# A change to a kernel

A Trainium2 kernel in raw Bass. Each change is traced through the code before it is run; then its result is given, and at the end why.

## The inputs

From the reference program:

~~~python
kernel_name = 'mk_decoder_postln_d2_seqx_r8_83b1b7'
~~~

The reference program's inputs, by name, type and shape:

~~~text
x: float32 [8, 128, 512]
ctx_4096: float32 [8, 128, 512]
L0_attn_Wq: float32 [512, 512]
L0_attn_bq: float32 [512]
L0_attn_Wk: float32 [512, 512]
L0_attn_bk: float32 [512]
L0_attn_Wv: float32 [512, 512]
L0_attn_bv: float32 [512]
L0_attn_Wo: float32 [512, 512]
L0_attn_bo: float32 [512]
L0_ffn_base_W: float32 [512, 512]
L0_ffn_gate_W: float32 [28, 512]
L0_ffn_lora_A: float32 [28, 8, 512]
L0_ffn_lora_B: float32 [28, 512, 8]
L1_attn_Wqkv: float32 [1536, 512]
L1_attn_q_ln_w: float32 [512]
L1_attn_q_ln_b: float32 [512]
L1_attn_k_ln_w: float32 [512]
L1_attn_k_ln_b: float32 [512]
L1_attn_Wout: float32 [512, 512]
L1_xattn_Wq: float32 [1536, 512]
L1_xattn_Wk: float32 [384, 512]
L1_xattn_Wv: float32 [384, 512]
L1_xattn_Wo: float32 [512, 1536]
L1_ffn_A: float32 [8, 16, 512]
L1_ffn_B: float32 [8, 512, 16]
L1_ffn_Wr: float32 [8, 512]
L1_ffn_br: float32 [8]
~~~

## The kernel

This version passes the check below. Parts that the changes do not touch are left out, as marked.

~~~python
from contextlib import ExitStack
import numpy as np
import concourse.bass as bass
from concourse import mybir
F32 = mybir.dt.float32
F32R = mybir.dt.float32r
BF16 = mybir.dt.bfloat16
ALU = mybir.AluOpType
ACT = mybir.ActivationFunctionType
AX = mybir.AxisListType.X
P = 128
B, L, D = 8, 128, 512
KT = D // P
SLOTS = 2
TRIPS = B // SLOTS
LAYERS = 6
H, HD = 32, 16
HT = P // HD
PAD = 2 * HD
GROUPS = P // PAD
STEPS = 4
LAG = 5
FIRST, LAST = -2 * STEPS, STEPS * B + 11
RING = 3
# ... lines 25 to 31 stand in the diff
GH = NE // 2
LH, LR = 8, 16
EPS = 1e-5
# ... lines 35 to 37 left out
TANK = 4096
PIECE = 512
def shape_constants():
# ... lines 41 to 69 left out
    row = np.arange(P) % PAD
    scale, shift = np.zeros((P, 4)), np.zeros((P, 4))
# ... lines 72 to 76 left out
    head = HT * np.arange(KT)[None, None, :] + 2 * np.arange(GROUPS)[None, :, None] + np.arange(2)[:, None, None]
# ... lines 78 to 92 left out
def nth(trip, per_trip, j, before=0):
    return trip * per_trip + (j + before)
def decoder(nc, a, out):
    A0, AC, MOE, A1, XA, FF = range(LAYERS)
    NORMED_BY_ACT = (MOE,)
    es = ExitStack()
    with es:
        place = [ARENA]
        def sb(name, shape, dt=F32):
            at = place[0]
            place[0] += -(-(2 if dt == BF16 else 4) * int(np.prod(shape[1:])) // 32) * 32
            assert place[0] <= ARENA_END, (name, place[0])
            return nc.alloc_sbuf_tensor_at(name, shape, dt, offset=at)
        def sem(name):
            return es.enter_context(nc.semaphore(name))
        def per_slot(name):
            return [sem(f"{name}{s}") for s in range(SLOTS)]
        both = range(SLOTS)
        NG = NE + NE * ER
        NX, NKV = XH * XD, XKV * XD
        NXO = NX // P
        NL = LH * LR + LH
        WORDS = 32832
        wr = sb("wr", [P, WORDS], F32R)
        def region(at, k, n, parts=P):
            hi = wr[0:parts, at:at + k * n].rearrange("p (k n) -> p k n", k=k)
            lo = wr[0:parts, at + k * n:at + 2 * k * n].rearrange("p (k n) -> p k n", k=k)
# ... lines 120 to 128 left out
        NXG = XG * XD
        AT_XK = HIGH
        AT_XQ = AT_XK + 2 * KT * NKV
        AT_AL = AT_XQ + XKV * 2 * KT * NXG
        AT_XV = LOW
        AT_XO = AT_XV + 2 * KT * NKV
        AT_BL = AT_XO + 2 * NXO * D
# ... lines 136 to 140 left out
        w_xq = [region(AT_XQ + g * 2 * KT * NXG, KT, NXG) for g in range(XKV)]
        w_xk = region(AT_XK, KT, NKV)
        w_xv, w_xo = region(AT_XV, KT, NKV), region(AT_XO, NXO, D)
# ... lines 144 to 153 left out
        qk_scale, qk_shift = [sb(f"qk_{n}", [P, 2, 2, KT]) for n in ("scale", "shift")]
# ... lines 155 to 157 left out
        half = sb("half", [P, 2])
        scratch = sb("scratch", [P, H])
        x_all = sb("x_all", [P, B, D])
# ... lines 161 to 167 stand in the diff
        qk = [early(f"qk{i}", [P, 4, KT, P], SPARE + i * 16 * P) for i in range(RING)]
        first_rows = qk[1][:, 0, :, :]
        pT = [early(f"pT{e}", [P, GROUPS, KT * P], SPARE + (RING + e) * 16 * P) for e in range(2)]
        at_hT = place[0]
        hTh = sb("hTh", [P, KT, SLOTS, 2, P], F32R)
# ... lines 173 to 179 stand in the diff
        lag_bank = [r_bank] * (B - 1) + [m_bank]
        corr_bank = [m_bank[1]] + [t_bank[b % 2] for b in range(1, B)]
        def xb(trip, s):
            return x_all[:, trip * SLOTS + s, :]
        def view(s, at, n, parts=P):
            return tank[s][0:parts, at:at + n]
        vv = [view(0, H * PAD * i, H * PAD) for i in range(2)]
# ... lines 187 to 203 left out
        spec = [[view(1 - r, D * i, D) for i in range(4)] for r in range(2)]
# ... lines 205 to 207 left out
        pr = [[view(1 - b % 2, 2048 + 512 * i, 512) for i in range(2)] for b in range(B)]
        pr[1] = sums_of[0][0:2]
        lagv = [view(1 - s, 3072, 512) for s in both]
# ... lines 211 to 227 stand in the diff
        def xq_of(trip, g):
# ... lines 229 to 237 stand in the diff
        def bank_of_xv(trip, s, n):
            return bank[1][0] if (trip, s, n) == (0, 1, 0) else bank[s][3]
# ... lines 240 to 258 left out
        xT_hi = per_slot("xT_hi")
# ... lines 260 to 325 left out
        ff_var = sem("ff_var")
        ff_rstd = sem("ff_rstd")
# ... lines 328 to 344 stand in the diff
        first_normed = sem("first_normed")
        xpT_psum = per_slot("xpT_psum")
        xpT_ready = per_slot("xpT_ready")
        xo_psum = per_slot("xo_psum")
        xo_hi = per_slot("xo_hi")
        xo_ready = per_slot("xo_ready")
# ... lines 351 to 364 left out
        NEGMAX, ROWMAX, ROWSUM = slice(32, 64), slice(64, 96), slice(96, 128)
        LAGNEG, LAGSUM = slice(128, 132), slice(132, 136)
        TOP2 = slice(136, 144)
        ONE_A, ONE_B, ONE_C = slice(144, 145), slice(145, 146), slice(146, 147)
# ... lines 369 to 372 left out
        def seq(trip, y, j=1):
            return nth(trip, 1, j, {A0: 0, MOE: 1, A1: 2, XA: 3}[y] * TRIPS)
        def branched(trip, y, j=1):
            return nth(trip, 1, j, {MOE: 0, XA: 1}[y] * TRIPS)
        def turned(trip, y):
            if y == MOE:
                return trip + 1
            if y == XA:
                return TRIPS + max(1, 2 * trip)
            return TRIPS + 2 * trip + (3 if trip + 1 < TRIPS else 2)
# ... lines 383 to 391 left out
        def heads_of(c):
            first = c * CH // HT * HT + c % (HT // CH)
# ... lines 394 to 468 left out
        def row_of(trip, s, per=1, j=1):
# ... lines 470 to 472 left out
        def f32(ap):
            return ap.bitcast(F32)
        def tiles(ap, k=KT):
            return ap.rearrange("p (k t) -> p k t", k=k)
# ... lines 477 to 488 left out
        def all_tiles(name, at, k, n, parts=P):
# ... lines 490 to 505 left out
            return tile_of("w_xk", AT_XK, NKV, trip) + columns_of_xq(0)[trip:trip + 1]
        def pieces_from_A1():
            xo = all_tiles("w_xo", AT_XO, NXO, D)
            n = NXG // P
            return (all_tiles("w_xv", AT_XV, KT, NKV) + columns_of_xq(1) + xo[0:n] + columns_of_xq(2) + xo[n:2 * n]
                    + columns_of_xq(3) + xo[2 * n:]
                    + [(a["w_al"].rearrange("p k n -> p (k n)"), KT * NL, P, AT_AL, KT * NL)] + all_tiles("w_bl", AT_BL, 1, D))
# ... lines 513 to 522 left out
        def _(sp):
            def row(src, b):
# ... lines 525 to 645 left out
        def _(pe):
            mm = nc.tensor.matmul
            def mm3(dst, lhs, rhs, start, stop):
                mm(dst, lhs[1], rhs[0], start=start, stop=False)
                mm(dst, lhs[0], rhs[1], start=False, stop=False)
                return mm(dst, lhs[0], rhs[0], start=False, stop=stop)
# ... lines 652 to 743 left out
            def hide_later(banks, turned_over):
                for n in range(2):
                    for g in range(GROUPS):
                        rows = (g + 2 * turned_over + n) % GROUPS
                        at, of = slice(g * PAD, (g + 1) * PAD), slice(rows * PAD, (rows + 1) * PAD)
                        ins = mm(tiles(banks[n][:, :])[at, :, at], ident16[of, of],
                                 causal16[of, turned_over, :].unsqueeze(1).broadcast_to([PAD, KT, PAD]), start=False, stop=True,
                                 skip_group_check=True)
                return ins
            def scores(l, i):
# ... lines 754 to 771 left out
                for m in range(KT):
                    at = slice(m * P, (m + 1) * P)
                    if scored(i):
                        for n in range(2):
                            g = slice((2 * rows + n) * PAD, (2 * rows + n + 1) * PAD)
                            ins = mm(s_bank[n][:, at], qk[b % RING][g, e, m, :], qk[b % RING][g, 2 + e, m, :], start=m == 0, stop=True,
                                     skip_group_check=True)
                    if scored(j):
                        for n in range(2):
                            g = slice((2 * rows_c + n) * PAD, (2 * rows_c + n + 1) * PAD)
                            ins = mm(t_bank[n][:, at], qk[c % RING][g, 2 + f, m, :], qk[c % RING][g, f, m, :], start=m == 0, stop=True,
                                     skip_group_check=True)
# ... lines 784 to 936 left out
            def cross_keys(trip):
                for s in both:
                    pe.wait_ge(cT_ready[s], one_of(trip))
                if trip == 0:
                    pe.wait_ge(branch_added, batch(1, B - 2))
                    pe.wait_ge(xq_ready, 1)
                    pe.wait_ge(xv_ready[1], 1)
                for i in KEY_TILES:
                    for k in range(KT):
                        ins = mm3(bank[i % 2][i // 2][:, :], pair(w_xk, ALL, k, slice(i * P, (i + 1) * P)),
                                  (hTh[:, k].rearrange("p s h t -> p (s h t)"), hTl[:, k].rearrange("p s h t -> p (s h t)")),
                                  k == 0, k == KT - 1)
                    ins.then_inc(xk_psum, 1)
# ... lines 950 to 964 left out
            def cross_q(trip, g, tiles_of_q=range(XG - 1)):
                for j in tiles_of_q:
                    if j == 0:
                        for s in both:
                            pe.wait_ge(xT_ready[s], halved_x(trip, XA))
                        pe.wait_ge(xq_ready, nth(trip, XKV, g))
                        if trip > 1 and g == 0:
# ... lines 972 to 1016 stand in the diff
                pe.wait_ge(w_split, FREE + PIECES_XO[g] + XG * XD // P)
                n = XG * XD // P
                for m in range(n):
                    ins = mm3(bank[s][3][:, :], (hTh[:, m, s, 0, :], hTl[:, m, s, 0, :]), pair(w_xo, ALL, g * n + m),
                              g == 0 and m == 0, g == XKV - 1 and m == n - 1)
                if g == XKV - 1:
                    ins.then_inc(branch_psum[s], 1)
            def routes_and_low(trip, s):
                pe.wait_ge(xT_hi[s], turned(trip, FF))
                if trip == 0:
                    pe.wait_ge(raw_loaded[0], loaded_piece(PIECES_REST, 0, 0, PIECES_XV))
                for k in range(KT):
                    ins = mm(ff_bank(trip, s)[:, 0:NL], plain_hT[:, k, s, 1, :], w_al[:, k, :], start=k == 0, stop=k == KT - 1)
                ins.then_inc(mix_psum, 1)
            def low_to_rank(trip, s):
                pe.wait_ge(mixed_ready, mix(trip, s, FF))
                nc.tensor.transpose(ff_bank(trip, s)[:, 0:P], low[s], ident[:, :]).then_inc(mixedT_psum, 1)
            def heads_out(trip, s):
# ... lines 1035 to 1037 left out
                mm(ff_bank(trip, s)[:, :], plain_hT[:, KT - 1, s, 0, :], w_bl, start=True, stop=True).then_inc(ff_psum, 1)
            def each(step, trip, *args):
                for s in both:
                    step(trip, s, *args)
# ... lines 1042 to 1158 left out
            for trip in range(TRIPS):
# ... lines 1160 to 1162 left out
                    each(cross_kept_values, trip, 0)
                cross_keys(trip)
                if behind:
# ... lines 1166 to 1172 stand in the diff
                        each(routes_and_low, trip - 1)
                    if g > 0:
                        each(cross_out, trip, g - 1)
                    if g + 2 == XKV and behind:
                        pe.wait_ge(xq_ready, nth(trip, XKV, XKV))
                        each(x_to_features, trip - 1, FF, 2)
# ... lines 1179 to 1199 left out
        def _(act):
            av = nc.scalar.activation
            copy = nc.scalar.copy
            def xT_split(trip, s, y, b):
                act.wait_ge(xT_psum[s], turned(trip, y))
                copy(hTh[:, :, s, 1, :], tiles(bank[s][b][:, :])).then_inc(xT_hi[s], 1)
            def xT_copied(trip, s, b):
                act.wait_ge(xT_psum[s], turned(trip, FF))
                copy(plain_hT[:, :, s, 1, :], tiles(bank[s][b][:, :])).then_inc(xT_hi[s], 1)
            def norm_x(trip, s):
                act.wait_ge(ln_rstd[s], normed(trip, MOE, 2))
                av(xb(trip, s), xb(trip, s), ACT.Identity, bias=st[s][:, SHIFT], scale=st[s][:, RSTD]).then_inc(x_ready[s], 1)
            def last_rows(b):
                s = b % 2
                act.wait_ge(ln_rstd[s], 2)
                av(x_all[:, b, :], x_all[:, b, :], ACT.Identity, bias=st[s][:, SHIFT], scale=st[s][:, RSTD]).then_inc(x_ready[s], 1)
            def split_hi(pieces, p, trip, per_trip, done):
                src, hi, _ = halves(pieces, p)
                act.wait_ge(raw_loaded[p % 2], loaded_piece(p, trip, per_trip, done))
                copy(hi, src).then_inc(w_hi, 1)
            def close_layer(trip):
                each(norm_x, trip)
            def x_rows_split(l, b):
                if l == 0:
                    act.wait_ge(xt_loaded[b % SLOTS], 16 * (b // SLOTS + 1))
# ... lines 1225 to 1252 left out
            def qk_split(l, i, b, parts=range(2)):
# ... lines 1254 to 1257 left out
                for e in parts:
                    for m in range(KT):
                        ins = av(qk[b % RING][:, 2 * i + e, m, :], m_bank[u % 2][:, m * P:(m + 1) * P], ACT.Identity,
                                 bias=qk_shift[:, i, e, m:m + 1], scale=qk_scale[:, i, e, m:m + 1])
# ... lines 1262 to 1346 left out
            def lag_exp(b):
# ... lines 1348 to 1351 left out
                for m in range(KT):
                    ins = av(corr_bank[b][:, m * P:(m + 1) * P], corr_bank[b][:, m * P:(m + 1) * P], ACT.Exp,
                             bias=st[b % 2][:, LAGNEG.start + m:LAGNEG.start + m + 1], scale=1.0)
                ins.then_inc(lagexp_ready, 1)
            def lag_weights(b):
                act.wait_ge(lagsum_ready, b + 1)
                for m in range(KT):
                    at = slice(m * P, (m + 1) * P)
                    ins = av(lage[b % 2][:, at], lage[b % 2][:, at], ACT.Copy,
                             scale=st[b % 2][:, LAGSUM.start + m:LAGSUM.start + m + 1])
                ins.then_inc(lagw_ready, 1)
            def lag_weightsT(b):
                act.wait_ge(lagwT_psum, b + 1)
                copy(lagv[b % 2], lag_bank[b][1][:, :]).then_inc(lagwT_ready, 1)
            def lag_spectrum(b):
                for i in range(2):
# ... lines 1368 to 1370 left out
                    copy(lagf[i][:, :], lag_bank[b][i][:, :]).then_inc(lagf_ready, 1)
            def norm_mixture(b):
                s = b % 2
                act.wait_ge(mixture_rstd, 2 * b + 2)
                av(x_all[:, b, :], x_all[:, b, :], ACT.Identity, bias=st[s][:, LAGSHIFT], scale=st[s][:, LAGRSTD]).then_inc(mixture_ready, 1)
# ... lines 1376 to 1400 left out
            def gated_split(trip, s):
                act.wait_ge(mixedT_psum, mix(trip, s, MOE))
                copy(hTh[0:GH * ER, 0:2, s, 0, :], tiles(bank[s][2][0:GH * ER, 0:2 * P], 2)).then_inc(inner_hi[s], 1)
            def context_split(trip, s):
                act.wait_ge(c_loaded[s], nth(trip, 16, 16, 16 * TRIPS))
                act.wait_ge(branch_psum[s], branched(trip, XA, 0))
# ... lines 1407 to 1411 left out
                elif trip == 0:
                    act.wait_ge(v_ready, batch(1, B - 1))
# ... lines 1414 to 1428 stand in the diff
                if trip == 0 and s == 0:
                    for e in range(2):
                        act.wait_ge(pv_psum[e], batch(1, B - 1))
                copy(xv[s][:, t * NKV:(t + 1) * NKV], bank_of_xv(trip, s, n)[:, 0:NKV]).then_inc(xv_ready[s], 1)
            def cross_q(trip, g):
                n = nth(trip, 2 * XKV, 2 * g)
# ... lines 1435 to 1464 stand in the diff
                    block = xp[1][:, j * XT:(j + 1) * XT]
                    ins = av(block, block, ACT.Copy, scale=st[1][:, ROWSUM.start + j:ROWSUM.start + j + 1])
                ins.then_inc(first_normed, 1)
            def probsT_by_act(trip, s, g):
                for i in range(2):
                    act.wait_ge(xpT_psum[s], nth(trip, 2 * XKV, 2 * g + i + 1))
                    copy(xpT[s][:, i * 512:(i + 1) * 512], bank[s][i][:, :]).then_inc(xpT_ready[s], 1)
# ... lines 1472 to 1478 stand in the diff
                   accum_out=st[s][:, ONE_B]).then_inc(mixexp_ready, 1)
            def low_copied(trip, s):
                act.wait_ge(mixedT_psum, mix(trip, s, FF))
                copy(plain_hT[:, KT - 1, s, 0, :], ff_bank(trip, s)[:, 0:P]).then_inc(low_ready, 1)
            def ff_norm(trip, s):
                act.wait_ge(ff_rstd, row_of(trip, s, 2, 2))
                _, _, rs, shift = ff_slots(trip)
                av(xb(trip, s), xb(trip, s), ACT.Identity, bias=st[s][:, shift], scale=st[s][:, rs]).then_inc(ff_ready, 1)
            def each(step, trip, *args):
                for s in both:
                    step(trip, s, *args)
# ... lines 1490 to 1557 left out
            act.wait_ge(xT_psum[1], turned(0, XA))
            copy(hTh[:, :, 1, 1, :], tiles(bank[0][0][:, :])).then_inc(xT_hi[1], 1)
# ... lines 1560 to 1571 left out
            for trip in range(TRIPS):
# ... lines 1573 to 1577 left out
                cross_keys(trip)
                if behind:
                    cross_kept_values(trip, 1, 1)
                cross_kept_values(trip, 0, 1)
# ... lines 1582 to 1590 stand in the diff
                        each(route_exp, trip - 1)
                    if (trip, g) == (0, 0):
                        first_norm()
                    for s in both:
# ... lines 1595 to 1602 stand in the diff
                if behind:
                    each(low_copied, trip - 1)
                if more:
                    each(xT_split, trip + 1, XA, 1)
# ... lines 1607 to 1616 left out
        def _(pool):
# ... lines 1618 to 1623 left out
            def steps_done(ins):
                pool_taken[0] += 1
                ins.then_inc(pool_step, 1)
                pool.wait_ge(pool_step, pool_taken[0])
# ... lines 1628 to 1643 left out
            def qk_tables():
                for i in range(2):
                    for e in range(2):
                        own, aug = row_scale[:, 2 * i + e:2 * i + e + 1], row_shift[:, 2 * i + e:2 * i + e + 1]
                        nc.gpsimd.tensor_scalar(qk_scale[:, i, e, :], norm_w[:, i, :], own, None, ALU.mult).then_inc(consts_ready, 1)
                        nc.gpsimd.tensor_scalar(qk_shift[:, i, e, :], norm_b[:, i, :], own, aug, ALU.mult, ALU.add).then_inc(consts_ready, 1)
# ... lines 1650 to 1714 left out
            def split_lo(pieces, p, trip, per_trip, done):
                src, hi, lo = halves(pieces, p)
                pool.wait_ge(w_hi, nth(trip, per_trip, p + 1, done))
                nc.gpsimd.tensor_tensor(lo, src, f32(hi), ALU.subtract).then_inc(w_split, 1)
            def split(pieces, p, trip, per_trip, before, alone):
                src, hi, lo = halves(pieces, p)
# ... lines 1721 to 1725 left out
            def each(step, *args):
                for s in both:
                    step(*args, s) if step is rstd else step(args[0], s, *args[1:])
# ... lines 1729 to 1863 left out
        def _(dve):
# ... lines 1865 to 1868 left out
            def steps_done(y, trip, ins):
                taken[0] += 1
                ins.then_inc(dve_step, 1)
                dve.wait_ge(dve_step, taken[0])
# ... lines 1873 to 1878 left out
            def x_rows_rest(l, b):
                dve.wait_ge(x_rows_hi, batch(l, b))
                hi, lo = x_place(l, b)
# ... lines 1882 to 1909 left out
            def biased(n, p):
                i, m = n // 2, n % 2 * 2
                if (i, p) == (0, 0):
                    dve.wait_ge(first_q, n + 1)
                    part = r_bank[n]
                else:
                    u = m_uses[0, PARTS[n], p]
                    dve.wait_ge(m_full[u % 2], u // 2 + 1)
                    part = m_bank[u % 2]
# ... lines 1919 to 2063 left out
            def lag_sums(b):
# ... lines 2065 to 2068 left out
                for m in range(KT):
                    at = slice(m * P, (m + 1) * P)
                    ins = v.scalar_tensor_tensor(out=lage[s][:, at], in0=lagv[s][:, at], scalar=PICKED, in1=corr_bank[b][:, at],
                                                 op0=ALU.is_le, op1=ALU.mult,
                                                 accum_out=st[s][:, LAGSUM.start + m:LAGSUM.start + m + 1])
# ... lines 2074 to 2091 left out
            def top_gates(trip, s):
# ... lines 2093 to 2097 left out
                v.tensor_scalar(st[s][:, ONE_A], st[s][:, TOP2][:, 0:1], -1.0, None, ALU.mult).then_inc(mixmax_ready, 1)
# ... lines 2099 to 2101 left out
            def gated(trip, s):
# ... lines 2103 to 2108 left out
                v.tensor_tensor(hg[s].rearrange("p (e r) -> p e r", e=NE), bank[s][0][:, NE:NG].rearrange("p (e r) -> p e r", e=NE),
                                e.unsqueeze(2).broadcast_to([P, NE, ER]), ALU.mult).then_inc(mixed_ready, 1)
            def gated_split(trip, s):
                dve.wait_ge(inner_hi[s], inner(trip, MOE))
                n = GH * ER
                v.tensor_tensor(hTl[0:n, 0:2, s, 0, :], tiles(bank[s][2][0:n, 0:2 * P], 2), f32(hTh[0:n, 0:2, s, 0, :]),
                                ALU.subtract).then_inc(mixedT_ready, 1)
            def context_split(trip, s):
                dve.wait_ge(inner_hi[s], inner(trip, XA))
                v.tensor_tensor(hTl[:, :, s, 0, :], tiles(cin[s][:, :]), f32(hTh[:, :, s, 0, :]), ALU.subtract
                                ).then_inc(cT_ready[s], 1)
            def cross_q(trip, g):
                hi, lo = xq_of(trip, g)
                dve.wait_ge(xq_hi, nth(trip, XKV, g + 1))
# ... lines 2123 to 2141 stand in the diff
                    v.tensor_copy(xpT[s][:, i * 512:(i + 1) * 512], bank[s][i][:, :]).then_inc(xpT_ready[s], 1)
            def norm_beside_act():
                dve.wait_ge(xp_ready[1], 2)
                both_sums = st[1][:, ROWSUM.start:ROWSUM.start + 4]
# ... lines 2146 to 2150 left out
                ins.then_inc(xpn_ready[1], 2)
            def cross_norm(trip, s, g):
                if (trip, s, g) == (0, 1, 0):
                    return norm_beside_act()
                for i in range(2):
                    dve.wait_ge(xp_ready[s], nth(trip, 2 * XKV, 2 * g + i + 1))
                    sums = st[s][:, ROWSUM.start + 2 * i:ROWSUM.start + 2 * i + 2]
                    steps_done(XA, trip, v.reciprocal(sums, sums))
                    for j in range(2):
                        block = xp[s][:, (2 * i + j) * XT:(2 * i + j + 1) * XT]
                        ins = v.tensor_scalar(block, block, sums[:, j:j + 1], None, ALU.mult)
                    ins.then_inc(xpn_ready[s], 1)
# ... lines 2163 to 2169 stand in the diff
                e = st[s][:, EIGHT]
                steps_done(FF, trip, v.tensor_tensor(e, ff_bank(trip, s)[:, LH * LR:NL], br_row[:, :], ALU.add))
                steps_done(FF, trip, v.tensor_reduce(st[s][:, ONE_C], e, AX, ALU.max))
                v.tensor_scalar(st[s][:, ONE_A], st[s][:, ONE_C], -1.0, None, ALU.mult).then_inc(mixmax_ready, 1)
            def routed(trip, s):
                dve.wait_ge(mixexp_ready, mix(trip, s, FF))
# ... lines 2176 to 2178 left out
                v.tensor_tensor(low[s].rearrange("p (h r) -> p h r", h=LH),
                                ff_bank(trip, s)[:, 0:LH * LR].rearrange("p (h r) -> p h r", h=LH),
                                e.unsqueeze(2).broadcast_to([P, LH, LR]), ALU.mult).then_inc(mixed_ready, 1)
# ... lines 2182 to 2195 left out
            def each(step, trip, *args):
                for s in both:
                    step(trip, s, *args)
            def last_norm(trip, s):
                _, mv, rs, _ = ff_slots(trip)
                dve.wait_ge(ff_rstd, row_of(trip, s, 2, 1))
                v.tensor_scalar(xb(trip, s), xb(trip, s), st[s][:, mv][:, 0:1], st[s][:, rs], ALU.subtract, ALU.mult).then_inc(ff_added, 1)
            def norm_x_of_cross(trip, s):
                dve.wait_ge(ln_rstd[s], normed(trip, XA, 1))
# ... lines 2205 to 2279 left out
            dve.wait_ge(xT_hi[1], turned(0, XA))
            v.tensor_tensor(hTl[:, :, 1, 1, :], tiles(bank[0][0][:, :]), f32(hTh[:, :, 1, 1, :]), ALU.subtract).then_inc(xT_ready[1], 1)
# ... lines 2282 to 2294 left out
            for trip in range(TRIPS):
                more, behind = trip + 1 < TRIPS, trip > 0
                if behind:
# ... lines 2298 to 2311 stand in the diff
                    if g > 0:
                        for s in both:
                            if not copied_by_act(trip, s, g):
                                cross_probsT(trip, s, g)
# ... lines 2316 to 2323 stand in the diff
                    if behind:
                        each(ff_add, trip - 1)
# ... lines 2326 to 2349 left out
def features_first(w):
    n, k = w.shape
    return np.ascontiguousarray(w.T.reshape(k // P, P, n).transpose(1, 0, 2))
def kernel(**inputs):
    import concourse.bacc as bacc
    from concourse.bass_utils import run_bass_kernel_spmd
    i = {k: np.asarray(v) for k, v in inputs.items()}
    consts = shape_constants()
# ... lines 2358 to 2367 stand in the diff
        "bo": i["L0_attn_bo"], "bv": i["L0_attn_bv"], "br": i["L1_ffn_br"],
        "w_gl": features_first(np.concatenate([i["L0_ffn_gate_W"], lora_a], 0)),
        "w_base": features_first(i["L0_ffn_base_W"]),
# ... lines 2371 to 2378 stand in the diff
    }
    norm_rows = np.stack([i[f"L1_attn_{n}_ln_{v}"] for v in "wb" for n in "qk"]).reshape(4, KT, P).transpose(2, 0, 1).reshape(P, 4 * KT)
    qk_bias = np.stack([i["L0_attn_bq"], i["L0_attn_bk"]]).reshape(2, KT, P).transpose(2, 0, 1).reshape(P, 2 * KT)
    arrays["small"] = np.concatenate([arrays["small"], norm_rows, qk_bias], 1)
    arrays = {k: np.ascontiguousarray(v) for k, v in arrays.items()}
    arrays["dft"] = arrays["dft"].reshape(P, 12 * P)
# ... lines 2385 to 2390 left out
~~~

## The check

Each version is built for the chip and then run in the instruction-level simulator with its race detector on. The run must end, and the outputs must be finite and agree with the reference within bounds. A version can fail by a data race, a semaphore race, a deadlock, NaN or inf, wrong values, a read of memory that it has not written, or a refusal by the build. The simulator fills memory that was never written with NaN and refuses most reads of bytes that still belong to an earlier tile.

## Change 1, to the kernel above

~~~diff
--- before.py
+++ after.py
@@ -25,7 +25,8 @@
 SPEC_AT = (0, 1, 2, 3, 0, 1, 2, 0)
 XH, XKV, XD = 16, 4, 96
 XG = XH // XKV
-WIDE, NARROW = 64, 32
+PART = P // XKV
+PARTS_OF_HEAD = XD // PART
 XT = 2 * L
 TOPK = int(2 * np.log(L))
 NE, ER = 28, 8
@@ -161,7 +162,8 @@
         cin = [sb(f"cin{s}", [P, D]) for s in both]
         at_tank = place[0]
         tank = [sb(f"tank{s}", [P, TANK]) for s in both]
-        st = [sb(f"stats{s}", [P, 176]) for s in both]
+        stats = sb("stats", [P, SLOTS, 176])
+        st = [stats[:, s, :] for s in both]
         lag2 = [early(f"lag2_{s}", [P, KT, 8], SPARE + 44 * P + 32 * s) for s in both]
         gate2 = [early(f"gate2_{s}", [P, 8], SPARE + 44 * P + 64 + 8 * s) for s in both]
         gates = [early(f"gates{s}", [P, 3, NE + 8], SPARE + 44 * P + 80 + 112 * s) for s in both]
@@ -173,7 +175,7 @@
         hTl = sb("hTl", [P, KT, SLOTS, 2, P], F32R)
         plain_hT = nc.alloc_sbuf_tensor_at("plain_hT", [P, KT, SLOTS, 2, P], F32, offset=at_hT)
         paired = sb("paired", [P, 1])
-        xk_split = sb("xk_split", [XD, SLOTS, 2, XT], F32R)
+        xk_last = sb("xk_last", [P, 2, SLOTS, XT], F32R)
         bank = [[es.enter_context(nc.psum_tensor(f"bank{s}_{i}", [P, 512], F32)) for i in range(4)] for s in both]
         s_bank, t_bank, r_bank = (bank[0][0], bank[0][2]), (bank[0][3], bank[1][0]), (bank[1][2], bank[1][3])
         m_bank = bank[0][1], bank[1][1]
@@ -211,17 +213,19 @@
         lage = [view(1 - s, 3584, 512) for s in both]
         hg = [view(0, 256 * s, NE * ER) for s in both]
         low = [view(0, 3840 + s * P, P) for s in both]
-        xkT = [view(s, 0, XKV * XT, XD) for s in both]
+        xk_parts = [nc.alloc_sbuf_tensor_at(f"xk{c}", [P, 2, SLOTS, XT], F32R, offset=at_tank + 4 * c * TANK) for c in range(2)] + [xk_last]
         xv = [view(s, 1024, 2 * NKV) for s in both]
         xp = [view(s, 1792, XG * XT) for s in both]
         xpT = [view(s, 2816, XG * XT) for s in both]
-        xq_parts = [wr[0:XD, at:at + XG * XT].rearrange("p (j s t) -> p j s t", j=XG, s=SLOTS) for at in (AT_AL, AT_BL)]
-        first_xq = [nc.alloc_sbuf_tensor_at(f"first_xq{i}", [XD, XG, SLOTS, P], F32R, offset=at_tank + 4 * (TANK + 1792 + i * XG * XT))
+        xq_parts = [wr[:, at:at + PARTS_OF_HEAD * XT].rearrange("p (c s t) -> p c s t", c=PARTS_OF_HEAD, s=SLOTS) for at in (AT_AL, AT_BL)]
+        first_xq = [nc.alloc_sbuf_tensor_at(f"first_xq{i}", [P, PARTS_OF_HEAD, SLOTS, P], F32R, offset=at_tank + 4 * (TANK + 1792 + i * XG * XT))
                     [:, :, :, :] for i in range(2)]
-        fourth = view(1, 3840, XT, XD).rearrange("p (s t) -> p s t", s=SLOTS)
-        xks = [(xk_split[:, s, 0, :], xk_split[:, s, 1, :]) for s in both]
-        places = ([(j * WIDE // P, j * WIDE % P, j, 0, WIDE) for j in range(4)]
-                  + [(4 * WIDE // P, j * NARROW, j, WIDE, NARROW) for j in range(4)])
+        def rows_of_group(n):
+            return slice(n * PART, (n + 1) * PART)
+        def scores_bank(n):
+            return bank[n // SLOTS][n % SLOTS]
+        def values_bank(s, g):
+            return bank[s][2 if g + 1 < XG else 0]
         KEY_TILES = (2, 0, 1)
         def copied_by_act(trip, s, g):
             return (s, g) == (1, 0) or (trip, s, g) == (0, 0, 1)
@@ -229,9 +233,9 @@
             return first_xq if (trip, g) == (0, 0) else xq_parts
         def xq_banks(trip, g):
             return bank[0][2], bank[0][0] if (trip, g) == (0, 0) else bank[1][2]
-        def two_heads(trip, g):
-            return xq_banks(trip, g)[0][:, :].rearrange("p (j s t) -> p j s t", j=2, s=SLOTS)
-        def third_head(trip, g):
+        def two_parts(trip, g):
+            return xq_banks(trip, g)[0][:, :].rearrange("p (c s t) -> p c s t", c=2, s=SLOTS)
+        def third_part(trip, g):
             return xq_banks(trip, g)[1][:, 0:XT].rearrange("p (s t) -> p s t", s=SLOTS)
         def ff_bank(trip, s):
             return bank[s][2] if trip + 1 < TRIPS else bank[s][0]
@@ -328,17 +332,15 @@
         ff_ready = sem("ff_ready")
         cT_ready = per_slot("cT_ready")
         xk_psum = sem("xk_psum")
+        xk_hi = sem("xk_hi")
         xk_ready = sem("xk_ready")
         xv_psum = per_slot("xv_psum")
         xv_ready = per_slot("xv_ready")
         xq_psum = sem("xq_psum")
-        xq_fourth = sem("xq_fourth")
         xq_hi = sem("xq_hi")
         xq_ready = sem("xq_ready")
-        xk_hi = per_slot("xk_hi")
-        xks_ready = per_slot("xks_ready")
-        xs_psum = per_slot("xs_psum")
-        xmax_ready = per_slot("xmax_ready")
+        xs_psum = sem("xs_psum")
+        xmax_ready = sem("xmax_ready")
         xp_ready = per_slot("xp_ready")
         xpn_ready = per_slot("xpn_ready")
         first_sums = sem("first_sums")
@@ -972,45 +974,51 @@
                             pe.wait_ge(ff_added, row_of(trip - 2, 1))
                         if g > 0:
                             pe.wait_ge(w_split, FREE + PIECES_XQ[g - 1] + KT)
+                        if g > 1:
+                            for s in both:
+                                pe.wait_ge(xo_ready[s], nth(trip, XG, g - 1))
                     for k in range(KT):
                         out_rows = xq_banks(trip, g)[j // 2][:, j % 2 * XT:(j % 2 + 1) * XT]
                         ins = mm3(out_rows, pair(w_xq[g], ALL, k, slice(j * P, (j + 1) * P)),
                                   (hTh[:, k, :, 1, :], hTl[:, k, :, 1, :]), k == 0, k == KT - 1)
                     if j > 0:
                         ins.then_inc(xq_psum, 1)
-            def cross_scores(trip, s, g):
-                pe.wait_ge(xks_ready[s], nth(trip, XKV, g + 1))
-                if g == 0:
-                    pe.wait_ge(xk_ready, nth(trip, NKV // P, 2 + s))
-                pe.wait_ge(xq_ready, nth(trip, XKV, g + 1))
-                hi, lo = xq_of(trip, g)
-                if g > 0:
-                    pe.wait_ge(xo_ready[s], nth(trip, XKV, g))
+            def cross_scores(trip, g):
+                pe.wait_ge(xk_ready, nth(trip, PARTS_OF_HEAD, PARTS_OF_HEAD))
+                pe.wait_ge(xq_ready, nth(trip, XG, g + 1))
+                for q_lo, k_lo in ((1, 0), (0, 1), (0, 0)):
+                    q = xq_of(trip, g)[q_lo]
+                    for c in range(PARTS_OF_HEAD):
+                        for s in both:
+                            for n in range(XKV):
+                                at = rows_of_group(n)
+                                ins = mm(scores_bank(n)[:, s * XT:(s + 1) * XT], q[at, c, s, :], xk_parts[c][at, k_lo, s, :],
+                                         start=q_lo == 1 and c == 0 and s == 0, stop=q_lo + k_lo == 0 and c + 1 == PARTS_OF_HEAD,
+                                         skip_group_check=True)
+                ins.then_inc(xs_psum, 1)
+            def cross_probsT(trip, s, g):
+                if s == 0:
+                    pe.wait_ge(xp_ready[1], nth(trip, 2 * XG, 2 * g + 1))
                 for i in range(2):
-                    for j in range(2):
-                        ins = mm3(bank[s][i][:, j * XT:(j + 1) * XT], (hi[:, 2 * i + j, s, :], lo[:, 2 * i + j, s, :]), xks[s], True, True)
-                    ins.then_inc(xs_psum[s], 1)
-            def cross_probsT(trip, s, g):
-                for i in range(2):
-                    pe.wait_ge(xpn_ready[s], nth(trip, 2 * XKV, 2 * g + i + 1))
+                    pe.wait_ge(xpn_ready[s], nth(trip, 2 * XG, 2 * g + i + 1))
                     if (trip, s, g, i) == (0, 1, 0, 1):
                         pe.wait_ge(first_normed, 1)
                     for j in range(4):
                         at = (4 * i + j) * P
                         ins = nc.tensor.transpose(bank[s][i][:, j * P:(j + 1) * P], xp[s][:, at:at + P], ident[:, :])
                     ins.then_inc(xpT_psum[s], 1)
-            def quarters(tile):
-                return [(row + part, j, first + part) for at, row, j, first, n in places if at == tile for part in range(0, n, NARROW)]
             def cross_values(trip, s, g):
-                pe.wait_ge(xpT_ready[s], nth(trip, 2 * XKV, 2 * g + 2))
+                pe.wait_ge(xpT_ready[s], nth(trip, 2 * XG, 2 * g + 2))
                 if g == 0:
                     pe.wait_ge(xv_ready[s], nth(trip, 2, 2))
-                for tile in range(XG * XD // P):
+                if g + 2 == XG and trip > 0:
+                    pe.wait_ge(xT_hi[s], turned(trip - 1, FF))
+                for c in range(PARTS_OF_HEAD):
                     for t in range(2):
-                        for row, j, first in quarters(tile):
-                            at = t * NKV + g * XD + first
-                            ins = mm(bank[s][0][row:row + NARROW, tile * P:(tile + 1) * P], xv[s][:, at:at + NARROW],
-                                     xpT[s][:, (2 * j + t) * P:(2 * j + t + 1) * P], start=t == 0, stop=t == 1)
+                        for n in range(XKV):
+                            at = t * NKV + n * XD + c * PART
+                            ins = mm(values_bank(s, g)[rows_of_group(n), c * P:(c + 1) * P], xv[s][:, at:at + PART],
+                                     xpT[s][:, (2 * n + t) * P:(2 * n + t + 1) * P], start=t == 0, stop=t == 1)
                 ins.then_inc(xo_psum[s], 1)
             def cross_out(trip, s, g):
                 pe.wait_ge(xo_ready[s], nth(trip, XKV, g + 1))
@@ -1166,7 +1174,7 @@
                     cross_kept_values(trip, 1, 1)
                 cross_kept_values(trip, 0, 1)
                 for g in range(XKV):
-                    each(cross_scores, trip, g)
+                    cross_scores(trip, g)
                     if g + 1 < XKV:
                         cross_q(trip, g + 1)
                     elif behind:
@@ -1414,15 +1422,8 @@
                 copy(hTh[:, :, s, 0, :], tiles(cin[s][:, :])).then_inc(inner_hi[s], 1)
             def cross_keys(trip):
                 for n_done, i in enumerate(KEY_TILES):
-                    act.wait_ge(xk_psum, nth(trip, NKV // P, n_done + 1))
-                    for tile, row, g, first, n in places:
-                        for s in both:
-                            if tile == i:
-                                ins = copy(xkT[s][first:first + n, g * XT:(g + 1) * XT],
-                                           bank[i % 2][i // 2][row:row + n, s * XT:(s + 1) * XT])
-                    ins.then_inc(xk_ready, 1)
-                    if i == 0:
-                        each(cross_split, trip, 0)
+                    act.wait_ge(xk_psum, nth(trip, PARTS_OF_HEAD, n_done + 1))
+                    copy(xk_parts[i][:, 0, :, :], bank[i % 2][i // 2][:, :].rearrange("p (s t) -> p s t", s=SLOTS)).then_inc(xk_hi, 1)
             def cross_kept_values(trip, s, n):
                 act.wait_ge(xv_psum[s], nth(trip, 2, n + 1))
                 t = 1 - n
@@ -1435,30 +1436,19 @@
                 hi = xq_of(trip, g)[0]
                 act.wait_ge(xq_psum, n + 1)
                 act.wait_ge(xq_ready, nth(trip, XKV, g))
-                copy(hi[:, 0:2, :, :], two_heads(trip, g)[0:XD])
-                for j in range(2):
-                    copy(fourth[j * NARROW:(j + 1) * NARROW], two_heads(trip, g)[XD:P, j])
+                copy(hi[:, 0:2, :, :], two_parts(trip, g))
                 act.wait_ge(xq_psum, n + 2)
-                copy(fourth[2 * NARROW:XD], third_head(trip, g)[XD:P]).then_inc(xq_fourth, 1)
-                copy(hi[:, 2, :, :], third_head(trip, g)[0:XD])
-                act.wait_ge(xq_fourth, nth(trip, XKV, g + 1))
-                copy(hi[:, 3, :, :], fourth).then_inc(xq_hi, 1)
-            def cross_split(trip, s, g):
-                act.wait_ge(xs_psum[s], nth(trip, 2 * XKV, 2 * g))
-                if g == 0:
-                    act.wait_ge(xk_ready, nth(trip, NKV // P, 2))
-                copy(xks[s][0], xkT[s][:, g * XT:(g + 1) * XT]).then_inc(xk_hi[s], 1)
-            def cross_probs(trip, s, g):
-                if (trip, s, g) == (0, 1, 0):
-                    act.wait_ge(xs_psum[s], 2)
-                for i in range(2):
-                    act.wait_ge(xmax_ready[s], nth(trip, 2 * XKV, 2 * g + i + 1))
-                    for j in range(2):
-                        h = 2 * i + j
-                        ins = av(xp[s][:, h * XT:(h + 1) * XT], bank[s][i][:, j * XT:(j + 1) * XT], ACT.Exp,
-                                 bias=st[s][:, NEGMAX.start + h:NEGMAX.start + h + 1], scale=XD ** -0.5,
-                                 accum_out=st[s][:, ROWSUM.start + h:ROWSUM.start + h + 1])
-                    ins.then_inc(xp_ready[s], 1)
+                copy(hi[:, 2, :, :], third_part(trip, g)).then_inc(xq_hi, 1)
+            def cross_probs(trip, g):
+                if (trip, g) == (0, 0):
+                    act.wait_ge(xs_psum, 1)
+                for n, s in ((0, 0), (0, 1), (1, 0), (1, 1), (2, 0), (3, 0), (2, 1), (3, 1)):
+                    act.wait_ge(xmax_ready, nth(trip, XKV * XG, XKV * g + n + 1))
+                    ins = av(xp[s][:, n * XT:(n + 1) * XT], scores_bank(n)[:, s * XT:(s + 1) * XT], ACT.Exp,
+                             bias=st[s][:, NEGMAX.start + n:NEGMAX.start + n + 1], scale=XD ** -0.5,
+                             accum_out=st[s][:, ROWSUM.start + n:ROWSUM.start + n + 1])
+                    if n % 2 == 1:
+                        ins.then_inc(xp_ready[s], 1)
             def first_norm():
                 act.wait_ge(first_sums, 1)
                 for j in range(2, 4):
@@ -1472,7 +1462,7 @@
             def cross_heads(trip, s, g):
                 act.wait_ge(xo_psum[s], nth(trip, XKV, g + 1))
                 n = XG * XD // P
-                copy(hTh[:, 0:n, s, 0, :], tiles(bank[s][0][:, 0:XG * XD], n)).then_inc(xo_hi[s], 1)
+                copy(hTh[:, 0:n, s, 0, :], tiles(values_bank(s, g)[:, 0:XG * XD], n)).then_inc(xo_hi[s], 1)
             def route_exp(trip, s):
                 act.wait_ge(mixmax_ready, mix(trip, s, FF))
                 av(st[s][:, EIGHT], st[s][:, EIGHT], ACT.Exp, bias=st[s][:, ONE_A], scale=1.0,
@@ -1582,9 +1572,7 @@
                 if trip > 1:
                     each(ff_norm, trip - 2)
                 for g in range(XKV):
-                    each(cross_probs, trip, g)
-                    if g == 0:
-                        cross_split(trip, 0, 1)
+                    cross_probs(trip, g)
                     if g + 1 < XKV:
                         cross_q(trip, g + 1)
                     elif behind:
@@ -1595,8 +1583,6 @@
                         if copied_by_act(trip, s, g):
                             probsT_by_act(trip, s, g)
                     for s in both:
-                        if g + 1 < XKV and (g, s) != (0, 0):
-                            cross_split(trip, s, g + 1)
                         if g + 2 == XKV and behind and s == 0:
                             each(xT_copied, trip - 1, 2)
                         cross_heads(trip, s, g)
@@ -2123,19 +2109,19 @@
                 if trip > 0 and g == 0:
                     for s in both:
                         dve.wait_ge(cT_ready[s], one_of(trip))
-                v.tensor_tensor(lo[:, 0:2, :, :], two_heads(trip, g)[0:XD], f32(hi[:, 0:2, :, :]), ALU.subtract)
-                v.tensor_tensor(lo[:, 2, :, :], third_head(trip, g)[0:XD], f32(hi[:, 2, :, :]), ALU.subtract)
-                v.tensor_tensor(lo[:, 3, :, :], fourth, f32(hi[:, 3, :, :]), ALU.subtract).then_inc(xq_ready, 1)
-            def cross_split(trip, s, g):
-                dve.wait_ge(xk_hi[s], nth(trip, XKV, g + 1))
-                v.tensor_tensor(xks[s][1], xkT[s][:, g * XT:(g + 1) * XT], f32(xks[s][0]), ALU.subtract).then_inc(xks_ready[s], 1)
-            def cross_max(trip, s, g):
-                for i in range(2):
-                    dve.wait_ge(xs_psum[s], nth(trip, 2 * XKV, 2 * g + i + 1))
-                    r = st[s][:, ROWMAX.start + 2 * i:ROWMAX.start + 2 * i + 2]
-                    steps_done(XA, trip, v.tensor_reduce(r, bank[s][i][:, :].rearrange("p (h t) -> p h t", h=2), AX, ALU.max))
-                    v.tensor_scalar(st[s][:, NEGMAX.start + 2 * i:NEGMAX.start + 2 * i + 2], r, -(XD ** -0.5), None, ALU.mult
-                                    ).then_inc(xmax_ready[s], 1)
+                v.tensor_tensor(lo[:, 0:2, :, :], two_parts(trip, g), f32(hi[:, 0:2, :, :]), ALU.subtract)
+                v.tensor_tensor(lo[:, 2, :, :], third_part(trip, g), f32(hi[:, 2, :, :]), ALU.subtract).then_inc(xq_ready, 1)
+            def cross_keys(trip):
+                for n_done, i in enumerate(KEY_TILES):
+                    dve.wait_ge(xk_hi, nth(trip, PARTS_OF_HEAD, n_done + 1))
+                    v.tensor_tensor(xk_parts[i][:, 1, :, :], bank[i % 2][i // 2][:, :].rearrange("p (s t) -> p s t", s=SLOTS),
+                                    f32(xk_parts[i][:, 0, :, :]), ALU.subtract).then_inc(xk_ready, 1)
+            def cross_max(trip, g):
+                dve.wait_ge(xs_psum, nth(trip, XG, g + 1))
+                for n in range(XKV):
+                    r = stats[:, :, ROWMAX.start + n]
+                    steps_done(XA, trip, v.tensor_reduce(r, scores_bank(n)[:, :].rearrange("p (s t) -> p s t", s=SLOTS), AX, ALU.max))
+                    v.tensor_scalar(stats[:, :, NEGMAX.start + n], r, -(XD ** -0.5), None, ALU.mult).then_inc(xmax_ready, 1)
             def cross_probsT(trip, s, g):
                 for i in range(2):
                     dve.wait_ge(xpT_psum[s], nth(trip, 2 * XKV, 2 * g + i + 1))
@@ -2163,7 +2149,7 @@
             def cross_heads(trip, s, g):
                 dve.wait_ge(xo_hi[s], nth(trip, XKV, g + 1))
                 n = XG * XD // P
-                v.tensor_tensor(hTl[:, 0:n, s, 0, :], tiles(bank[s][0][:, 0:XG * XD], n), f32(hTh[:, 0:n, s, 0, :]), ALU.subtract
+                v.tensor_tensor(hTl[:, 0:n, s, 0, :], tiles(values_bank(s, g)[:, 0:XG * XD], n), f32(hTh[:, 0:n, s, 0, :]), ALU.subtract
                                 ).then_inc(xo_ready[s], 1)
             def routes(trip, s):
                 dve.wait_ge(mix_psum, mix(trip, s, FF))
@@ -2298,14 +2284,13 @@
                     each(context_split, trip)
                     each(norm_x_of_cross, trip - 1)
                     cross_q(trip, 0)
-                each(cross_split, trip, 0)
+                cross_keys(trip)
                 for g in range(XKV):
-                    each(cross_max, trip, g)
+                    cross_max(trip, g)
                     if g + 1 == XKV and behind:
                         each(routes, trip - 1)
                     each(cross_norm, trip, g)
                     if g == 0:
-                        cross_split(trip, 0, 1)
                         cross_probsT(trip, 0, 0)
                     if g + 1 < XKV:
                         cross_q(trip, g + 1)
@@ -2316,8 +2301,6 @@
                     if g + 1 == XKV and behind:
                         each(routed, trip - 1)
                     for s in both:
-                        if g + 1 < XKV and (g, s) != (0, 0):
-                            cross_split(trip, s, g + 1)
                         cross_heads(trip, s, g)
                 if more:
                     each(xT_split, trip + 1, XA, 1)
@@ -2358,10 +2341,9 @@
     turned, x_turned = [i[n].transpose(0, 2, 1).reshape(B, KT, P, L).transpose(0, 2, 1, 3).reshape(B, P, D) for n in ("ctx_4096", "x")]
     lora_a = i["L0_ffn_lora_A"].reshape(NE * ER, D)
     lora_b = i["L0_ffn_lora_B"].transpose(0, 2, 1).reshape(2, GH * ER, D).transpose(1, 0, 2)
-    head = np.arange(XH).reshape(XH // 4, 4, 1) * XD
-    by_column_tile = np.concatenate([(head + part).reshape(XH // 4, -1) for part in (np.arange(WIDE), np.arange(WIDE, XD))], 1).ravel()
-    by_tile = np.concatenate([(4 * g + h) * XD + part for g in range(XKV) for j in range(3)
-                              for h, part in ((j, np.arange(XD)), (3, np.arange(j * NARROW, (j + 1) * NARROW)))])
+    part = np.arange(PARTS_OF_HEAD)[:, None, None] * PART + np.arange(PART)
+    kv_by_part = (np.arange(XKV)[None, :, None] * XD + part).ravel()
+    by_part = np.concatenate([((XG * np.arange(XKV)[None, :, None] + j) * XD + part).ravel() for j in range(XG)])
     arrays = {
         "x": i["x"], "xT": x_turned, "ctx": i["ctx_4096"], "ctxT": turned,
         **{"w0_" + n: features_first(i[f"L0_attn_W{n}"]).reshape(P, KT * D) for n in "qkvo"},
@@ -2371,8 +2353,8 @@
         "w_lb": lora_b,
         "w_qkv1": features_first(i["L1_attn_Wqkv"]),
         "w_o1": features_first(i["L1_attn_Wout"]),
-        "w_xq": features_first(i["L1_xattn_Wq"][by_tile]), "w_xk": features_first(i["L1_xattn_Wk"][by_column_tile[:XKV * XD]]),
-        "w_xv": features_first(i["L1_xattn_Wv"]), "w_xo": features_first(i["L1_xattn_Wo"][:, by_column_tile]),
+        "w_xq": features_first(i["L1_xattn_Wq"][by_part]), "w_xk": features_first(i["L1_xattn_Wk"][kv_by_part]),
+        "w_xv": features_first(i["L1_xattn_Wv"]), "w_xo": features_first(i["L1_xattn_Wo"][:, by_part]),
         "w_al": features_first(np.concatenate([i["L1_ffn_A"].reshape(LH * LR, D), i["L1_ffn_Wr"]], 0)),
         "w_bl": i["L1_ffn_B"].transpose(0, 2, 1).reshape(LH * LR, 1, D),
         **consts,
~~~

### Trace

1. The hunks, in order.
- Constants: `PART = 32`, `PARTS_OF_HEAD = 3` replace `WIDE`, `NARROW`.
- `stats` [P,2,176] replaces two tiles, with `st[s]` as views.
- `xk_last` replaces `xk_split`.
- Views: `xk_parts`, `xq_parts`, `first_xq`, `scores_bank`, `values_bank`. `xkT`, `fourth`, `xks`, `places` go.
- `two_parts` and `third_part` are renamed from the head versions.
- Semaphores: `xk_hi`, `xs_psum`, `xmax_ready` become single; `xq_fourth`, `xks_ready` go.
- PE: `cross_q` gains an `xo_ready` wait; `cross_scores`, `cross_probsT`, `cross_values` are rewritten; the loop calls `cross_scores(trip, g)` once.
- ACT: `cross_keys`, `cross_q`, `cross_probs`, `cross_heads`, and the loop.
- DVE: `cross_q`, `cross_keys`, `cross_max`, `cross_heads`, and the loop.
- Host: `kv_by_part`, `by_part`.

2. Space. `stats` is 2*176*4 = 1408 bytes, the sum of the two old tiles. `xk_last` is 2*2*256*4 = 4096 bytes per partition, as `xk_split` was. Nothing grows. `xk_parts[0:2]` are words 0 to 1023 of each tank; `xv` begins at 1024. A `first_xq` part uses 768 of its 1024 words. These closings are by arithmetic.

3. Does the host order match the parts? Key row c*128 + n*32 + r is feature 32c + r of kv head n. Query column tile c of group j holds the same feature of head 4n + j at rows 32n. Each of the four row groups therefore contracts matching features, summed over c = 0..2. Values write head n's part c to rows 32n of column block c, and `w_xo` columns follow `by_part`. The mapping closes.

4. Score accumulation. `scores_bank(0..3)` is bank[0][0], bank[0][1], bank[1][0], bank[1][1]. Each bank gets matmuls from a single row tile, so the row-tile collision that the Trainium skill's PSUM page describes does not arise. `start=q_lo == 1 and c == 0 and s == 0` clears the bank once; the s = 1 half then finds its bits clear and overwrites. Later terms add. K = 32 at partitions 0, 32, 64, 96 is a legal tile position. This closes.

5. Value accumulation. The output is 32 rows in quadrant n, t = 0 starting and t = 1 adding. A later c's start clears bits only after the earlier c has finished. Four column tiles in one bank use disjoint quadrants. Closed.

6. Key split. ACT copies hi and increments `xk_hi`; DVE waits for n_done+1, subtracts, and increments `xk_ready`; PE waits for three. Over trip 0 the values are 1, 2, 3, and on trip 3 they are 10, 11, 12. All 128 rows are written before the scores read them. The two engines use the same `KEY_TILES` order, so the counts name the same tile.

7. Max and exp. `stats[:, :, ROWMAX.start + n]` is [128,2], step 176; the reduce gives two values. `xmax_ready` reaches 16*trip + 4g + n + 1, which is the ACT wait. ACT's order ends each pair with n odd, giving `xp_ready[s]` 2g+1 then 2g+2. The counts agree.

8. Transposes over scores still being read? s = 0 writes bank[0][0:2], holding heads n = 0, 1 of both slots. `pe.wait_ge(xp_ready[1], nth(trip, 2 * XG, 2 * g + 1))` covers slot 1 and `xpn_ready[0]` covers slot 0. For s = 1, i = 0, bank[1][0] holds n = 2. `xpn_ready[1]` at 2g+1 promises only the exp of (1,1); the exp of (2,1) follows (3,0) on ACT. If PE issues both slots' transposes before any values, that read is unordered in group 1, for one. If values(0) come between, `xpT_ready[0]` comes from DVE after both norms and covers most cases. The call order is in lines left out, so this remains conditional.

9. The new value bank. `values_bank(s, g)` is bank[s][2] for g = 0, 1, 2. `xq_banks(trip, g)` is bank[0][2] and bank[1][2] for every call but (0,0). PE issues `cross_scores(trip, g)`, then `cross_q(trip, g + 1)`, so the q of group g+1 lies in those banks when the values of group g are written. The added `xo_ready` wait orders q(g) after values(g-2). What orders values(g) after the reads of q(g+1)?

10. Take a middle trip, g = 0, s = 0. `cross_values` waits for `xpT_ready[s]` at 8*trip + 2 and `xv_ready[s]`; its other wait needs g = 2. The xpT copies for (0,0) are made by DVE, since `copied_by_act` is false there on every trip. DVE issues `if g == 0: cross_probsT(trip, 0, 0)` before `if g + 1 < XKV: cross_q(trip, g + 1)`. So `xpT_ready[0]` is complete before DVE has read `two_parts(trip, 1)`, which is all of bank[0][2]. The value matmuls write columns 0..383 there.

11. Does another path order them? `xv_ready` is raised by ACT before the group loop. `xpn_ready[1]` is raised by `cross_norm`, also ahead of DVE's `cross_q`. In trip 0 `first_normed` follows ACT's hi copy, but not DVE's lo subtraction. The wait `xq_ready` for q(1) stands in `cross_scores(trip, 1)`. The removed code had `cross_scores` at g wait for `xo_ready[s]` at nth(trip, XKV, g), so values(0) are issued before scores(1), and that later wait comes too late. The printed waits leave it open.

12. For g = 1, 2 in later trips, DVE's xpT copies come after its `cross_q(g + 1)`, which itself waits for `xq_hi`, so both reads are covered. In trip 0 `copied_by_act(0, 0, 1)` puts the g = 1, s = 0 copies on ACT, after ACT's hi copy but unordered with DVE's lo read: a second instance. At g = 3 the values move to bank[s][0], which was drained by the xpT copies.

13. Timing at step 10. After the xpT copy lands, DVE goes on to subtract over bank[0][2], 512 fp32 columns, while PE's value matmuls become ready at the same event. The Trainium skill's PSUM page says a TensorE write beside a VectorE read of one bank and quadrant is not arbitrated; it raises a collision and corrupts the read. Only an unseen wait between lines 1179 and 1199 could prevent it, and the old placement in bank[s][0] needed none.

14. Ranking. The values of (trip, 0, 0) against the reads of q(1) in bank[0][2] are met first, in trip 0's first group. The conditional overlap of step 8 comes next. No semaphore count was found unreachable, and the arithmetic is consistent. The forecast is a data race on a PSUM bank.

Verdict before the run: it fails with a data race (chance of passing: 13 in 100).

### Result

The version failed with a data race.

~~~text
PsumBankConflict: PSUM bank conflict (core 0): PE WRITE(bank0_2) and the earlier DVE READ(bank0_2) both use PSUM bank 2, partitions 0-31, and nothing orders them: the earlier instruction is DVE instruction #807 and engine PE is only synchronized with DVE instructions through #806.
Prior Instruction I-12965 : DVE TensorTensor wait:S[xq_hi]>=2 out=[dt.float32r@wr_49_set+15360:[[32832, 128], [1, 512]]] in=[dt.float32@bank0_2_set:[[512, 128], [1, 512]], dt.float32@wr_49_set+31744:[[32832, 128], [1, 512]]] op=AluOpType.subtract 
Current Instruction I-5556 :  PE Matmult wait:S[xv_ready0]>=2 out=[dt.float32@bank0_2_set:[[512, 32], [1, 128]]] in=[dt.float32@tank0_65_set+2816:[[4096, 128], [1, 128]], dt.float32@tank0_65_set+1024:[[4096, 128], [1, 32]]] start_tensor_calc=True stop_tensor_calc=False tile_size=(128, 32) tile_position=(0, 0) 
~~~

## Trying a fix

Steps 9 to 11 found this: the PE write of `bank0_2`, after `xv_ready0` reached 2, is values (0, 0, 0); DVE #807, after `xq_hi` reached 2, subtracts over `two_parts(0, 1)`, while PE knows only #806. The repair must order `xq_ready`. Two sibling gaps: step 8's transposes, and `routes_and_low` overwriting group 2's values since `cross_scores` lost its `xo_ready` wait.

~~~diff
--- before.py
+++ after.py
@@ -998,6 +998,5 @@
                 ins.then_inc(xs_psum, 1)
             def cross_probsT(trip, s, g):
-                if s == 0:
-                    pe.wait_ge(xp_ready[1], nth(trip, 2 * XG, 2 * g + 1))
+                pe.wait_ge(xp_ready[1], nth(trip, 2 * XG, 2 * g + s + 1))
                 for i in range(2):
                     pe.wait_ge(xpn_ready[s], nth(trip, 2 * XG, 2 * g + i + 1))
@@ -1012,4 +1011,6 @@
                 if g == 0:
                     pe.wait_ge(xv_ready[s], nth(trip, 2, 2))
+                if g + 1 < XG:
+                    pe.wait_ge(xq_ready, nth(trip, XG, g + 2))
                 if g + 2 == XG and trip > 0:
                     pe.wait_ge(xT_hi[s], turned(trip - 1, FF))
@@ -1179,4 +1180,6 @@
                         cross_q(trip, g + 1)
                     elif behind:
+                        for s in both:
+                            pe.wait_ge(xo_ready[s], nth(trip, XKV, XKV - 1))
                         each(routes_and_low, trip - 1)
                     if g > 0:
~~~

The count 4 * trip + g + 2 of `xq_ready` follows both DVE reads of q(g + 1), whose matmuls PE issues before the transposes, so no cycle appears. The exp wait depends only on scores and maxima, and `xo_ready` at 4 * trip + 3 comes from group 2, already issued. Space and arithmetic stay as they were. The remaining risk is another bank reuse in left-out lines that relied on the removed waits. Chance of passing: 77 in 100.

The patched version passed the check.

The run confirms that the three hunks pass together; none was tested alone, and the patched version was not run on a chip. The `xq_ready` wait cures the fault. It holds both slots' values until both lo reads end, giving up that overlap, though slot 0 needs the `bank[0][2]` read alone. In trip 0, group 0, the raised `xp_ready[1]` count adds nothing. That matmuls of q(g + 1) precede the transposes rests on left-out call order.

## Why change 1 failed

The rule comes from the Trainium skill's PSUM page: a TensorE write and a VectorE read of one bank and quadrant need ordering, since nothing arbitrates between them. Before the change the values went to `bank[s][0]`, which the queries of a next group never used, so no wait on their readers was needed. On a chip an overlap raises a collision error and gives wrong read data, so a chip would be harmed; not run there.

The trace in hindsight. The forecast was right, and steps 10 and 11 decided it. The message settles their doubt for trip 0, group 0, slot 0, and shows that the unseen lines of step 13 held no wait that saves that matmul. Step 8 is too broad in one place: in trip 0, group 0, `norm_beside_act` waits for `xp_ready[1]` at 2 before it raises `xpn_ready[1]`, so there that count covers the exp of (2,1) too. Elsewhere its doubt rested on left-out call order. The patched version closes it by asking slot 1 for 2g + 2; no run shows whether it was a fault.

Step 12's list is incomplete: by the printed waits slot 1 of group 0 is also exposed in each trip, because `copied_by_act` gives its copies to ACT while DVE's third-part read may still go on; no run shows it alone.

The trace also missed a second user of the new value bank: at g = 3, `routes_and_low(trip - 1, s)` writes `ff_bank`, which is `bank[s][2]`, and no printed wait orders it after `cross_heads` has read the values of group 2. The patched version adds `pe.wait_ge(xo_ready[s], nth(trip, XKV, XKV - 1))` before that call; no run shows that overlap alone.

To carry over. When a matmul output moves to a PSUM bank that another stage also uses, check that the waits issued up to it cover the earlier reads of that bank and quadrant on every other engine, not only the producers of its operands; a semaphore raised earlier on the same engine says nothing of that engine's later reads.
